# A change to a kernel

A Trainium2 kernel in raw Bass. Each change is traced through the code before it is run; then its result is given, and at the end why.

## The inputs

From the reference program:

~~~python
kernel_name = 'mk_prb_d1_jaxref_r8_d8fdde'
_drawn_inputs = setup_inputs
def setup_inputs(seed: int=0):
    np.random.seed(seed)
    _w = jnp.asarray
    def _L0_attn_setup():
        import jax, jax.numpy as jnp
        import numpy as np
        FEATS = 128
        HEAD = 16
        HEAD_DIM = FEATS // HEAD
        EPS = 1e-12
        def _l2norm(t):
            n = jnp.sqrt(jnp.sum(t * t, axis=-1, keepdims=True))
            return t / jnp.maximum(n, EPS)
        key = jax.random.key(seed)
        ks = jax.random.split(key, 10)
        s = 0.02
        inp = {'x': jax.random.normal(ks[0], (4, 256, FEATS), dtype=jnp.float32), 'Wq': jax.random.normal(ks[1], (FEATS, FEATS), dtype=jnp.float32) * s, 'bq': jnp.zeros((FEATS,), dtype=jnp.float32), 'Wk': jax.random.normal(ks[2], (FEATS, FEATS), dtype=jnp.float32) * s, 'bk': jnp.zeros((FEATS,), dtype=jnp.float32), 'Wv': jax.random.normal(ks[3], (FEATS, FEATS), dtype=jnp.float32) * s, 'bv': jnp.zeros((FEATS,), dtype=jnp.float32), 'Wo': jax.random.normal(ks[4], (FEATS, FEATS), dtype=jnp.float32) * s, 'bo': jnp.zeros((FEATS,), dtype=jnp.float32), 'm': jnp.full((HEAD,), 0.5, dtype=jnp.float32)}
        return inp
    _L0_attn_in = _L0_attn_setup()
    def _L0_ffn_setup():
        import jax, jax.numpy as jnp
        import numpy as np
        D_MODEL = 128
        HIDDEN = 512
        N_EXPERTS = 8
        TOP_K = 2
        key = jax.random.key(seed)
        k_x, k_r, k_w1, k_w2 = jax.random.split(key, 4)
        x = jax.random.normal(k_x, (2, 128, D_MODEL), dtype=jnp.float32)
        Wr = jax.random.normal(k_r, (D_MODEL, N_EXPERTS), dtype=jnp.float32) * 0.02
        W1 = jax.random.normal(k_w1, (N_EXPERTS, D_MODEL, HIDDEN), dtype=jnp.float32) * 0.02
        W2 = jax.random.normal(k_w2, (N_EXPERTS, HIDDEN, D_MODEL), dtype=jnp.float32) * 0.02
        return {'x': x, 'Wr': Wr, 'W1': W1, 'W2': W2}
    _L0_ffn_in = _L0_ffn_setup()
    _d = {'L0_attn_x': _L0_attn_in['x'], 'L0_attn_Wq': _L0_attn_in['Wq'], 'L0_attn_bq': _L0_attn_in['bq'], 'L0_attn_Wk': _L0_attn_in['Wk'], 'L0_attn_bk': _L0_attn_in['bk'], 'L0_attn_Wv': _L0_attn_in['Wv'], 'L0_attn_bv': _L0_attn_in['bv'], 'L0_attn_Wo': _L0_attn_in['Wo'], 'L0_attn_bo': _L0_attn_in['bo'], 'L0_attn_m': _L0_attn_in['m'], 'L0_ffn_Wr': _L0_ffn_in['Wr'], 'L0_ffn_W1': _L0_ffn_in['W1'], 'L0_ffn_W2': _L0_ffn_in['W2']}
    _x0 = _d['L0_attn_x']
    _d['L0_attn_x'] = jax.random.normal(jax.random.fold_in(jax.random.key(seed), 1), (32, 256, 128), dtype=_x0.dtype)
    del _x0
    return _d
def setup_inputs(seed=0):
    import zlib
    import numpy as np
    out = dict(_drawn_inputs(seed))
    spreads = {'L0_attn_bq': (0.0, 0.642),
     'L0_attn_bk': (0.0, 0.312),
     'L0_attn_bv': (0.0, 0.311),
     'L0_attn_bo': (0.0, 0.1),
     'L0_attn_m': (0.5, 0.6)}
    factors = {'L0_attn_Wk': 3.613, 'L0_attn_Wv': 3.775}
    for name, (base, spread) in spreads.items():
        noise = np.random.default_rng([zlib.crc32(name.encode()), seed]).standard_normal(out[name].shape)
        drawn = base * np.exp(spread * noise) if base else spread * noise
        out[name] = jnp.asarray(drawn.astype(out[name].dtype))
    for name, factor in factors.items():
        out[name] = (out[name] * factor).astype(out[name].dtype)
    return out
~~~

## The kernel

This version passes the check below. Parts that the changes do not touch are left out, as marked.

~~~python
from contextlib import ExitStack
import numpy as np
import concourse.bass as bass
from concourse import mybir
F32 = mybir.dt.float32
BF16 = mybir.dt.bfloat16
I32 = mybir.dt.int32
U32 = mybir.dt.uint32
ALU = mybir.AluOpType
ACT = mybir.ActivationFunctionType
AX = mybir.AxisListType
P = 128
NB, NT, F = 32, 256, 128
S = NT // P
TILES = NB * S
TOKENS = NB * NT
H, HD = 16, 8
E, HID = 8, 512
HC = HID // P
REGION = 8448
assert REGION >= TOKENS + P and REGION % 256 == 0
TOK, GAP = 2 * F, 2 * F + 1
ROW = 2 * F + 2
PAD_TOKEN = float(1 << 20)
FT = TOKENS // P + E
XCH = 4
U, U2 = 4, 8
# ... lines 28 to 36 left out
def wait(eng, sem, n):
    if not (isinstance(n, int) and n <= 0):
        eng.wait_ge(sem, n)
def fixed_first(eng, sem, n, *later):
    for value in later:
        if not isinstance(value, int):
            eng.compute_val(value)
    eng.wait_ge(sem, n)
def stage(u, i, r, lag, count, fn):
    if isinstance(i, int) and not 0 <= i - lag < count:
        return
    fn(i - lag, (r - lag) % u)
def block_kernel(nc, x, Wq, bq, Wk, bk, Wv, bv, Wo, bo, m, Wr, W1, W2, out):
    ctx = ExitStack()
    with ctx:
        def sb(name, shape, dt=F32):
            return ctx.enter_context(nc.sbuf_tensor(name, shape, dt))
        def sem(name):
            return ctx.enter_context(nc.semaphore(name))
        x_sb = sb("x_sb", [P, NB, S * F])
        w1_sb = sb("w1_sb", [P, E, HID])
        w2_sb = sb("w2_sb", [P, E, HC * F])
        wqk = sb("wqk", [P, 2 * F])
        wvr = sb("wvr", [P, F + E])
        wo = sb("wo", [P, F])
        ident = sb("ident", [P, P])
        head_scale = sb("head_scale", [P, F])
        tri = sb("tri", [P, P], BF16)
        ones = sb("ones", [P, P], BF16)
        region0 = sb("region0", [1, S, E], BF16)
        NBIAS = 2 * F + F + E + F
# ... lines 68 to 75 stand in the diff
        m_row = sb("m_row", [P, H])
        m_work = sb("m_work", [P, 4, H])
        rowi = sb("rowi", [P, 2], I32)
        coli = sb("coli", [P, 2, P], I32)
# ... lines 80 to 91 stand in the diff
        squares = sb("squares", [P, U, S * 2 * F])
        sumsq = sb("sumsq", [P, U, S * 2 * H])
        clamped = sb("clamped", [P, U, S * 2 * H])
        norm = sb("norm", [P, U, S * 2 * H])
# ... lines 96 to 103 left out
        topidx = sb("topidx", [P, U, S, E], U32)
        onehot = sb("onehot", [P, U, S, E], BF16)
        seen = sb("seen", [P, S, E], BF16)
        prefix1 = sb("prefix1", [P, U, S, E])
# ... lines 108 to 120 stand in the diff
        weight = sb("weight", [P, U2, 1])
        w1_now = sb("w1_now", [P, U2, HID])
        gT = sb("gT", [P, U2, P])
        hT = sb("hT", [P, U2, HID])
        orows = sb("orows", [P, U2, F])
        banks = [ctx.enter_context(nc.psum_tensor(f"bank{i}", [P, 512], F32)) for i in range(8)]
        turn_ps, vr_ps, kvT_ps, mat_ps, place_ps, o_ps = banks[0:6]
        qk_ps = banks[6:8]
        gT_ps, h_ps, y_ps = banks[0:2], banks[2:4], banks[4:6]
        rows_dram = nc.dram_tensor("rows_dram", (E * REGION + P, ROW), F32, kind="Internal").ap()
        x_loaded = [sem(f"x_loaded{c}") for c in range(NB // XCH)]
        w_loaded, bias_loaded, ffn_loaded = sem("w_loaded"), sem("bias_loaded"), sem("ffn_loaded")
        consts_pool, pool_chain = sem("consts_pool"), sem("pool_chain")
        dve_chain = sem("dve_chain")
        exp_m, sigmoid_m = sem("exp_m"), sem("sigmoid_m")
        bias_ready, scale_ready = sem("bias_ready"), sem("scale_ready")
        stats_ready, meanvar_ready, std_ready = sem("stats_ready"), sem("meanvar_ready"), sem("std_ready")
        rstd_ready, shift_ready = sem("rstd_ready"), sem("shift_ready")
        xn_ready = sem("xn_ready")
        xT_in_psum, xT_ready = sem("xT_in_psum"), sem("xT_ready")
        qk_in_psum, vr_in_psum = sem("qk_in_psum"), sem("vr_in_psum")
        q_ready, squares_ready, vr_ready = sem("q_ready"), sem("squares_ready"), sem("vr_ready")
        sumsq_ready, clamped_ready = sem("sumsq_ready"), sem("clamped_ready")
        norm_ready, rnorm_ready = sem("norm_ready"), sem("rnorm_ready")
        kn_ready, qn_ready = sem("kn_ready"), sem("qn_ready")
        qT_in_psum, qT_ready = sem("qT_in_psum"), sem("qT_ready")
        kvT_in_psum, kvT_ready = sem("kvT_in_psum"), sem("kvT_ready")
        mat_in_psum, mat_ready = sem("mat_in_psum"), sem("mat_ready")
        o_in_psum, sum_ready = sem("o_in_psum"), sem("sum_ready")
# ... lines 150 to 158 stand in the diff
        w1_staged = sem("w1_staged")
        gT_in_psum, gT_ready = sem("gT_in_psum"), sem("gT_ready")
        h_in_psum, hT_ready = sem("h_in_psum"), sem("hT_ready")
        y_in_psum, orows_ready = sem("y_in_psum"), sem("orows_ready")
        stored = [sem(f"stored{r}") for r in range(U2)]
# ... lines 164 to 167 left out
        def one(ap):
            return ap.rearrange("p a f -> p (a f)")
        def after_round(eng, sems, c, r, per_use):
            u = len(sems)
            if not (isinstance(c, int) and c < u):
                eng.wait_ge(sems[r], (c - r) // u * per_use)
        HEAD1, END1 = 12, NB + 10
        HEAD2, END2 = 8, FT + 3
        ctx.enter_context(nc.allow_low_precision(reason="row numbers are integers below 2^24"))
# ... lines 177 to 193 stand in the diff
                sp.wait_ge(scattered[r], 16 * S * (NB // U))
            sp.wait_ge(pads_written, 16 * (E + 1))
            def load_rows(j, r):
# ... lines 197 to 203 stand in the diff
                sp.wait_ge(stored[r], 16 * (FT // U2))
        @block.gpsimd
        def _(pool):
            G = nc.gpsimd
            G.memset(pad_rows[:], 0.0).then_inc(pool_chain, 1)
            G.memset(ident[:], 0.0)
            G.memset(tri[:], 1.0)
# ... lines 211 to 224 stand in the diff
            pool.wait_ge(pool_chain, 2)
            G.affine_select(out=ident[:], in_=ident[:], compare_op=ALU.not_equal, fill=1.0, base=0,
# ... lines 227 to 234 stand in the diff
                pool.wait_ge(sumsq_ready, c + 1)
                wait(pool, norm_ready, c - U + 1)
                G.tensor_scalar(clamped[:, r, :], sumsq[:, r, :], 1e-24, None, ALU.max).then_inc(clamped_ready, 1)
            def scale_q(c, r):
                pool.wait_ge(rnorm_ready, c + 1)
                pool.wait_ge(q_ready, c + 1)
                wait(pool, qT_in_psum, c - U + 1)
                G.tensor_tensor(qn[:, r, :].rearrange("p (s g d) -> p s g d", s=S, d=HD),
                                q_raw[:, r, :].rearrange("p (s g d) -> p s g d", s=S, d=HD),
                                rnorm[:, r, :, 0:H].unsqueeze(3).broadcast_to([P, S, H, HD]),
                                ALU.mult).then_inc(qn_ready, 1)
            def logit_gap(c, r):
                pool.wait_ge(top_ready, c + 1)
                G.tensor_tensor(info[:, bass.ds(c * S, S), 1], top8[:, r, :, 0], top8[:, r, :, 1],
                                ALU.subtract).then_inc(gap_ready, 1)
            def copy_info(c, r):
                pool.wait_ge(gap_ready, c + 1)
                after_round(pool, scattered, c, r, 16 * S)
                G.tensor_copy(rows[:, r, :, TOK:ROW], info[:, bass.ds(c * S, S), :]).then_inc(info_ready, 1)
# ... lines 254 to 272 stand in the diff
                pool.wait_ge(orows_ready, j + 1)
                pool.wait_ge(token_ready, j + 1)
                G.indirect_dma_start(
                    out_rows, bass.IndirectOffsetOnAxis(ap=token[:, r, :], axis=0),
                    orows[:, r, :], None, bounds_check=TOKENS - 1, oob_is_err=False).then_inc(stored[r], 16)
            def step2(i, r):
                stage(U2, i, r, 3, FT, store)
            steps(pool, U2, HEAD2, FT, END2, step2)
        @block.scalar
        def _(act):
            A = nc.scalar
            act.dma_start(m_row[:], m.partition_broadcast(P)).then_inc(bias_loaded, 16)
# ... lines 285 to 312 stand in the diff
                A.copy(xnT[:, r, :], turn_ps[:, 0:S * P]).then_inc(xT_ready, 1)
# ... lines 314 to 323 stand in the diff
                wait(act, topidx_ready, c - U + 1)
                A.copy(vr[:, r], vr_ps[:, 0:S * (F + E)].rearrange("p (s f) -> p s f", s=S)).then_inc(vr_ready, 1)
            def norms(c, r):
                act.wait_ge(clamped_ready, c + 1)
                wait(act, rnorm_ready, c - U + 1)
                A.activation(norm[:, r, :], clamped[:, r, :], ACT.Sqrt).then_inc(norm_ready, 1)
            def qT_copy(c, r):
                act.wait_ge(qT_in_psum, c + 1)
                wait(act, o_in_psum, c - U + 1)
# ... lines 333 to 355 stand in the diff
                wait(act, weight_ready, j - U2 + 1)
                A.activation(tanh_gap[:, r, :], grows[:, r, GAP:GAP + 1], ACT.Tanh, scale=0.5).then_inc(tanh_ready, 1)
            def gelu(j, r):
                act.wait_ge(h_in_psum, j + 1)
                wait(act, y_in_psum, j - U2 + 1)
                A.activation(hT[:, r, :], h_ps[r % 2][:], ACT.Gelu).then_inc(hT_ready, 1)
            def step2(i, r):
                stage(U2, i, r, 0, FT, tanh)
                stage(U2, i, r, 1, FT, gelu)
            steps(act, U2, HEAD2, FT, END2, step2)
        @block.vector
        def _(dve):
            V = nc.vector
            links = [0]
            def link(ins):
                links[0] += 1
                ins.then_inc(dve_chain, 1)
                dve.wait_ge(dve_chain, links[0])
# ... lines 374 to 388 stand in the diff
                dve.wait_ge(exp_m, 1)
                link(V.tensor_scalar(m_work[:, 1, :], m_work[:, 0, :], 1.0, None, ALU.add))
                V.reciprocal(m_work[:, 2, :], m_work[:, 1, :]).then_inc(sigmoid_m, 1)
            def scale_matrix():
                link(V.tensor_scalar(rowi[:, 1:2], rowi[:, 0:1], 3, None, ALU.arith_shift_right))
                link(V.tensor_scalar(coli[:, 1, :], coli[:, 0, :], 3, None, ALU.arith_shift_right))
                link(V.tensor_copy(rowf[:], rowi[:, 1:2]))
                link(V.tensor_scalar(same_head[:], coli[:, 1, :], rowf[:, 0:1], None, ALU.is_equal))
                dve.wait_ge(exp_m, 2)
                V.tensor_tensor(heads(head_scale[:]), heads(same_head[:]),
                                m_work[:, 3, :].unsqueeze(2).broadcast_to([P, H, HD]), ALU.mult).then_inc(scale_ready, 1)
            def statistics(c, r):
                if isinstance(c, int):
                    dve.wait_ge(x_loaded[c // XCH], 16)
                if isinstance(c, int) and c == HEAD1 - 1:
                    for n in range(HEAD1 // XCH, NB // XCH):
                        dve.wait_ge(x_loaded[n], 16)
                wait(dve, meanvar_ready, c - U + 1)
                for s in range(S):
# ... lines 408 to 427 stand in the diff
                V.tensor_reduce(sumsq[:, r, :], heads(squares[:, r, :]), AX.X, ALU.add).then_inc(sumsq_ready, 1)
            def top(c, r):
                fixed_first(dve, consts_pool, 3, c + 1, c - U + 1)
                dve.wait_ge(vr_ready, c + 1)
                wait(dve, gap_ready, c - U + 1)
                for s in range(S):
                    ins = V.max(top8[:, r, s, :], vr[:, r, s, F:F + E])
                ins.then_inc(top_ready, 1)
            def top_index(c, r):
                fixed_first(dve, consts_pool, 3, c + 1, c - U + 1)
                dve.wait_ge(top_ready, c + 1)
                wait(dve, onehot_ready, c - U + 1)
                for s in range(S):
                    ins = V.max_index(topidx[:, r, s, :], top8[:, r, s, :], vr[:, r, s, F:F + E])
                ins.then_inc(topidx_ready, 1)
            def one_hot(c, r):
                dve.wait_ge(topidx_ready, c + 1)
                wait(dve, seen_ready, c - U + 1)
                V.tensor_tensor(onehot[:, r], expert_no[:].unsqueeze(1).broadcast_to([P, S, E]),
                                topidx[:, r, :, 0:1].broadcast_to([P, S, E]), ALU.is_equal).then_inc(onehot_ready, 1)
            def mask_prefix(c, r):
                dve.wait_ge(prefix_in_psum, c + 1)
                wait(dve, place_ready, c - U + 1)
                V.tensor_tensor(prefix1[:, r], place_ps[:, 0:S * E].rearrange("p (s e) -> p s e", s=S),
                                onehot[:, r], ALU.mult).then_inc(prefix1_ready, 1)
                wait(dve, seen_ready, c)
                V.tensor_tensor(seen[:], seen[:], onehot[:, r], ALU.add).then_inc(seen_ready, 1)
            def find_place(c, r):
                dve.wait_ge(prefix1_ready, c + 1)
                after_round(dve, scattered, c, r, 16 * S)
                V.tensor_reduce(place[:, r, :], prefix1[:, r], AX.X, ALU.add).then_inc(place_ready, 1)
            def reciprocal_norms(c, r):
                dve.wait_ge(norm_ready, c + 1)
                wait(dve, qn_ready, c - U + 1)
                wait(dve, kn_ready, c - U + 1)
# ... lines 463 to 469 stand in the diff
                                rnorm[:, r, :, H:2 * H].unsqueeze(3).broadcast_to([P, S, H, HD]),
                                ALU.mult).then_inc(kn_ready, 1)
            def mask_kvT(c, r):
                dve.wait_ge(kvT_in_psum, c + 1)
                wait(dve, mat_in_psum, c - U + 1)
                V.tensor_tensor(kvT[:, r, :], kvT_ps[:, 0:F], head_scale[:], ALU.mult).then_inc(kvT_ready, 1)
            def add_attention(c, r):
                dve.wait_ge(o_in_psum, c + 1)
                dve.wait_ge(info_ready, c + 1)
                V.tensor_tensor(rows[:, r, :, F:2 * F], o_ps[:, 0:S * F].rearrange("p (s f) -> p s f", s=S),
                                one(x_sb[:, bass.ds(c, 1), :]).rearrange("p (s f) -> p s f", s=S), ALU.add
# ... lines 481 to 534 stand in the diff
                dve.wait_ge(gT_in_psum, j + 1)
                wait(dve, h_in_psum, j - U2 + 1)
                V.tensor_copy(gT[:, r, :], gT_ps[r % 2][:, 0:P]).then_inc(gT_ready, 1)
# ... lines 538 to 541 left out
            def weight_of(j, r):
                dve.wait_ge(tanh_ready, j + 1)
                wait(dve, orows_ready, j - U2 + 1)
                V.tensor_scalar(weight[:, r, :], tanh_gap[:, r, :], 0.5, 0.5, ALU.mult, ALU.add
                                ).then_inc(weight_ready, 1)
            def finish(j, r):
# ... lines 548 to 550 left out
                V.scalar_tensor_tensor(out=orows[:, r, :], in0=y_ps[r % 2][:, 0:F], scalar=weight[:, r, :],
                                       in1=grows[:, r, F:2 * F], op0=ALU.mult, op1=ALU.add
                                       ).then_inc(orows_ready, 1)
            def step2(i, r):
                stage(U2, i, r, 0, FT, gT_copy)
                stage(U2, i, r, 0, FT, stage_w1)
                stage(U2, i, r, 1, FT, weight_of)
                stage(U2, i, r, 2, FT, finish)
                stage(U2, i, r, 0, FT, token_of)
            steps(dve, U2, HEAD2, FT, END2, step2)
# ... lines 561 to 583 stand in the diff
                    o = vr_ps[:, s * (F + E):(s + 1) * (F + E)]
                    T.matmul(o, ones[0:3, :], bias_parts[:, 2 * F:3 * F + E], start=True, stop=False)
                    ins = T.matmul(o, xnT[:, r, s * P:(s + 1) * P], wvr[:], start=False, stop=True)
                ins.then_inc(vr_in_psum, 1)
                wait(pe, kn_ready, c - 1)
                for s in range(S):
                    o = qk_ps[r % 2][:, s * 2 * F:(s + 1) * 2 * F]
                    T.matmul(o, ones[0:3, :], bias_parts[:, 0:2 * F], start=True, stop=False)
                    ins = T.matmul(o, xnT[:, r, s * P:(s + 1) * P], wqk[:], start=False, stop=True)
                ins.then_inc(qk_in_psum, 1)
            def earlier_tokens(last):
                T.matmul(place_ps[:, 0:S * E], ones[0:1, :], region0[0:1], start=True, stop=False)
                for s in range(S):
                    ins = T.matmul(place_ps[:, 0:S * E], ones[:], seen[:, s:s + 1, :].broadcast_to([P, S, E]),
                                   start=False, stop=last and s == S - 1)
                return ins
            def prefixes(c, r):
# ... lines 601 to 604 left out
                T.matmul(place_ps[:, E:2 * E], ones[:], onehot[:, r, 0, :], start=False, stop=False)
                T.matmul(place_ps[:, 0:S * E], tri[:], onehot[:, r], start=False, stop=True
                         ).then_inc(prefix_in_psum, 1)
            def kv_product(c, r):
# ... lines 609 to 611 left out
                for s in range(S):
                    ins = T.matmul(kvT_ps[:, 0:F], vr[:, r, s, 0:F], kn[:, r, s * F:(s + 1) * F],
                                   start=(s == 0), stop=(s == S - 1))
                ins.then_inc(kvT_in_psum, 1)
            def with_wo(c, r):
                pe.wait_ge(kvT_ready, c + 1)
                wait(pe, mat_ready, c)
                T.matmul(mat_ps[:, 0:F], kvT[:, r, :], wo[:], start=True, stop=True).then_inc(mat_in_psum, 1)
            def attend(c, r):
                pe.wait_ge(qT_ready, c + 1)
                pe.wait_ge(mat_ready, c + 1)
                wait(pe, sum_ready, c)
                T.matmul(o_ps[:, 0:S * F], ones[0:3, :], out_bias2[:].rearrange("p s f -> p (s f)"),
                         start=True, stop=False)
                for s in range(S):
                    ins = T.matmul(o_ps[:, s * F:(s + 1) * F], qnT[:, r, s * P:(s + 1) * P], mat[:, r, :],
# ... lines 628 to 644 stand in the diff
            pe.wait_ge(qT_ready, NB)
            pe.wait_ge(kvT_ready, NB)
            pe.wait_ge(mat_ready, NB)
            pe.wait_ge(sum_ready, NB)
            def g_transpose(j, r):
                pe.wait_ge(g_loaded[r], (j - r) // U2 * 16 + 16)
                wait(pe, gT_ready, j - 1)
                T.transpose(gT_ps[r % 2][:, 0:P], grows[:, r, 0:F], ident[:]).then_inc(gT_in_psum, 1)
            def up(j, r):
                pe.wait_ge(gT_ready, j + 1)
                pe.wait_ge(w1_staged, j + 1)
                wait(pe, hT_ready, j - 1)
                for n in range(HC):
                    ins = T.matmul(h_ps[r % 2][:, n * P:(n + 1) * P], w1_now[:, r, n * P:(n + 1) * P],
# ... lines 659 to 665 stand in the diff
                    ins = T.matmul(y_ps[r % 2][:, 0:F], hT[:, r, n * P:(n + 1) * P],
                                   one(w2_sb[:, bass.ds(e, 1), n * F:(n + 1) * F]),
                                   start=(n == 0), stop=(n == HC - 1))
                ins.then_inc(y_in_psum, 1)
            def step2(i, r):
                stage(U2, i, r, 0, FT, g_transpose)
                stage(U2, i, r, 1, FT, up)
                stage(U2, i, r, 2, FT, down)
            steps(pe, U2, HEAD2, FT, END2, step2)
# ... lines 675 to 695 left out
~~~

## The check

Each version is built for the chip and then run in the instruction-level simulator with its race detector on. The run must end, and the outputs must be finite and agree with the reference within bounds. A version can fail by a data race, a semaphore race, a deadlock, NaN or inf, wrong values, a read of memory that it has not written, or a refusal by the build. The simulator fills memory that was never written with NaN and refuses most reads of bytes that still belong to an earlier tile.

## Change 1, to the kernel above

~~~diff
--- before.py
+++ after.py
@@ -68,8 +68,7 @@
         bias3 = sb("bias3", [3, NBIAS])
         rest3 = sb("rest3", [3, 2, NBIAS])
         part3 = sb("part3", [3, 2, NBIAS], BF16)
-        pick3 = sb("pick3", [3, 3])
-        sum3 = sb("sum3", [3, 2, NBIAS])
+        below = sb("below", [3, 2])
         bias_parts = sb("bias_parts", [3, NBIAS], BF16)
         out_bias2 = sb("out_bias2", [3, S, F], BF16)
         expert_no = sb("expert_no", [P, E])
@@ -80,12 +79,15 @@
         rowf = sb("rowf", [P, 1])
         same_head = sb("same_head", [P, P])
         eps = sb("eps", [P, 1])
+        tile_no = sb("tile_no", [P, 1])
+        first_tile = sb("first_tile", [P, E])
+        ones8 = sb("ones8", [P, E])
         rstd = sb("rstd", [P, TILES])
         shift = sb("shift", [P, TILES])
         info = sb("info", [P, TILES, 2])
         stats = sb("stats", [P, U, S, 6])
         meanvar = sb("meanvar", [P, U, S, 2])
-        std = sb("std", [P, U, S])
+        std = sb("std", [P, U * S])
         xn = sb("xn", [P, U, S * F])
         xnT = sb("xnT", [P, U, S * P])
         q_raw = sb("q_raw", [P, U, S * F])
@@ -108,13 +110,12 @@
         place = sb("place", [P, U, S], I32)
         rows = sb("rows", [P, U, S, ROW])
         pad_rows = sb("pad_rows", [P, ROW])
-        te = sb("te", [1, 6, E])
-        te_i = sb("te_i", [1, 3, E], I32)
-        tile_no = sb("tile_no", [1, FT])
-        reached = sb("reached", [1, 2, FT, E])
-        tj = sb("tj", [1, 3, FT])
-        tile_expert = sb("tile_expert", [1, FT], I32)
-        tile_row = sb("tile_row", [1, FT], I32)
+        ends_i = sb("ends_i", [1, E], I32)
+        up_i = sb("up_i", [P, 2, E], I32)
+        tiles = sb("tiles", [P, 3, E])
+        reached = sb("reached", [P, 2, E])
+        entry = sb("entry", [P, 5])
+        table = sb("table", [1, 2, P], I32)
         grows = sb("grows", [P, U2, ROW])
         token = sb("token", [P, U2, 1], I32)
         tanh_gap = sb("tanh_gap", [P, U2, 1])
@@ -150,9 +151,10 @@
         top_ready, topidx_ready, gap_ready = sem("top_ready"), sem("topidx_ready"), sem("gap_ready")
         onehot_ready, seen_ready = sem("onehot_ready"), sem("seen_ready")
         prefix_in_psum, prefix1_ready, place_ready = sem("prefix_in_psum"), sem("prefix1_ready"), sem("place_ready")
-        info_ready, rown_ready = sem("info_ready"), sem("rown_ready")
+        info_ready, rown_ready, rown2_ready = sem("info_ready"), sem("rown_ready"), sem("rown2_ready")
         scattered = [sem(f"scattered{r}") for r in range(U)]
-        ends_in_psum, ends_ready, table_ready = sem("ends_in_psum"), sem("ends_ready"), sem("table_ready")
+        ends_in_psum, ends_ready = sem("ends_in_psum"), sem("ends_ready")
+        entries_ready, table_in_psum, table_ready = sem("entries_ready"), sem("table_in_psum"), sem("table_ready")
         pads_written = sem("pads_written")
         g_loaded = [sem(f"g_loaded{r}") for r in range(U2)]
         token_ready, tanh_ready, weight_ready = sem("token_ready"), sem("tanh_ready"), sem("weight_ready")
@@ -177,17 +179,23 @@
         block = ctx.enter_context(nc.Block())
         @block.sync
         def _(sp):
-            for c in range(NB // XCH):
+            def load_x(c):
                 b = slice(c * XCH, (c + 1) * XCH)
                 sp.dma_start(x_sb[:, b, :], x_dram[:, b, :]).then_inc(x_loaded[c], 16)
+            load_x(0)
+            for dst, src in ((wvr[:, 0:F], Wv), (wvr[:, F:F + E], Wr), (wqk[:, 0:F], Wq), (wqk[:, F:2 * F], Wk),
+                             (wo[:], Wo)):
+                sp.dma_start(dst, src).then_inc(w_loaded, 16)
+            for c in range(1, NB // XCH):
+                load_x(c)
             sp.dma_start(w1_sb[:], W1.rearrange("e d h -> d e h")).then_inc(ffn_loaded, 16)
             sp.dma_start(w2_sb[:].rearrange("p e (c d) -> p e c d", c=HC),
                          W2.rearrange("e (c p) d -> p e c d", p=P)).then_inc(ffn_loaded, 16)
             sp.wait_ge(consts_pool, 1)
             sp.dma_start(rows_dram[E * REGION:E * REGION + P, :], pad_rows[:]).then_inc(pads_written, 16)
             sp.wait_ge(ends_ready, 1)
-            for e in range(E):
-                end = sp.value_load(te_i[0:1, 2, e:e + 1], min_val=0, max_val=E * REGION)
+            ends = [sp.value_load(ends_i[0:1, e:e + 1], min_val=0, max_val=E * REGION) for e in range(E)]
+            for end in ends:
                 sp.dma_start(rows_dram[bass.ds(end, P), :], pad_rows[:]).then_inc(pads_written, 16)
             sp.wait_ge(table_ready, 1)
             for r in range(U):
@@ -197,7 +205,7 @@
                 wait(sp, orows_ready, j - U2 + 1)
                 wait(sp, token_ready, j - U2 + 1)
                 wait(sp, gT_in_psum, j - U2 + 1)
-                row = sp.value_load(tile_row[0:1, bass.ds(j, 1)], min_val=0, max_val=E * REGION)
+                row = sp.value_load(table[0:1, 1, bass.ds(j, 1)], min_val=0, max_val=E * REGION)
                 sp.dma_start(grows[:, r, :], rows_dram[bass.ds(row, P), :]).then_inc(g_loaded[r], 16)
             steps(sp, U2, HEAD2, FT, FT, load_rows)
             for r in range(U2):
@@ -211,14 +219,16 @@
             G.memset(ones[:], 1.0)
             G.memset(seen[:], 0.0)
             G.memset(eps[:], 1e-5)
-            G.memset(pick3[:], 0.0).then_inc(pool_chain, 1)
+            G.memset(ones8[:], 1.0)
+            G.memset(below[:], -1.0).then_inc(pool_chain, 1)
             pool.wait_ge(pool_chain, 1)
             G.memset(pad_rows[:, TOK:TOK + 1], PAD_TOKEN).then_inc(consts_pool, 1)
             def iota(dst, pattern, lane):
                 return G.iota(dst, pattern, base=0, channel_multiplier=lane, allow_small_or_imprecise_dtypes=True)
             iota(region0[0:1], [[0, S], [REGION, E]], 0)
             iota(expert_no[:], [[1, E]], 0)
-            iota(tile_no[0:1, :], [[1, FT]], 0)
+            iota(tile_no[:], [[0, 1]], 1)
+            iota(first_tile[:], [[REGION // P, E]], 0)
             iota(info[:, :, 0], [[NT, NB], [1, S]], S)
             iota(rowi[:, 0:1], [[0, 1]], 1)
             iota(coli[:, 0, :], [[1, P]], 0).then_inc(consts_pool, 1)
@@ -227,8 +237,8 @@
                             pattern=[[-1, P]], channel_multiplier=1)
             G.affine_select(out=tri[:], in_=tri[:], compare_op=ALU.is_gt, fill=0.0, base=0,
                             pattern=[[1, P]], channel_multiplier=-1)
-            G.affine_select(out=pick3[:], in_=pick3[:], compare_op=ALU.not_equal, fill=1.0, base=0,
-                            pattern=[[-1, 3]], channel_multiplier=1).then_inc(consts_pool, 1)
+            G.affine_select(out=below[:], in_=below[:], compare_op=ALU.is_gt, fill=0.0, base=0,
+                            pattern=[[-1, 2]], channel_multiplier=1).then_inc(consts_pool, 1)
             pool.wait_ge(consts_pool, 3)
             def clamp(c, r):
                 fixed_first(pool, consts_pool, 3, c + 1, c - U + 1)
@@ -254,19 +264,22 @@
             def scatter(c, r):
                 fixed_first(pool, consts_pool, 3, c + 1)
                 pool.wait_ge(rown_ready, c + 1)
+                pool.wait_ge(rown2_ready, c + 1)
                 pool.wait_ge(sum_ready, c + 1)
                 pool.wait_ge(place_ready, c + 1)
                 pool.wait_ge(info_ready, c + 1)
-                for s in range(S):
-                    G.indirect_dma_start(
-                        rows_dram, bass.IndirectOffsetOnAxis(ap=place[:, r, s:s + 1], axis=0),
-                        rows[:, r, s, :], None).then_inc(scattered[r], 16)
+                scatter_tile(c, r, 0)
+            def scatter_tile(c, r, s):
+                G.indirect_dma_start(
+                    rows_dram, bass.IndirectOffsetOnAxis(ap=place[:, r, s:s + 1], axis=0),
+                    rows[:, r, s, :], None).then_inc(scattered[r], 16)
             def step1(i, r):
+                stage(U, i, r, 8, NB, scale_q)
                 stage(U, i, r, 10, NB, scatter)
+                stage(U, i, r, 7, NB, clamp)
+                stage(U, i, r, 10, NB, lambda c, q: scatter_tile(c, q, 1))
+                stage(U, i, r, 7, NB, logit_gap)
                 stage(U, i, r, 8, NB, copy_info)
-                stage(U, i, r, 6, NB, logit_gap)
-                stage(U, i, r, 5, NB, clamp)
-                stage(U, i, r, 6, NB, scale_q)
             steps(pool, U, HEAD1, NB, END1, step1)
             def store(j, r):
                 fixed_first(pool, table_ready, 1, j + 1)
@@ -285,28 +298,28 @@
             for n, b in enumerate((bq, bk, bv)):
                 act.dma_start(bias3[:, n * F:(n + 1) * F], b.partition_broadcast(3)).then_inc(bias_loaded, 16)
             act.dma_start(bias3[:, NBIAS - F:NBIAS], bo.partition_broadcast(3)).then_inc(bias_loaded, 16)
-            for dst, src in ((wqk[:, 0:F], Wq), (wqk[:, F:2 * F], Wk), (wvr[:, 0:F], Wv), (wvr[:, F:F + E], Wr),
-                             (wo[:], Wo)):
-                act.dma_start(dst, src).then_inc(w_loaded, 16)
             act.wait_ge(bias_loaded, 16 * 5)
             A.activation(m_work[:, 0, :], m_row[:], ACT.Exp, scale=-1.0).then_inc(exp_m, 1)
             act.wait_ge(sigmoid_m, 1)
             A.activation(m_work[:, 3, :], m_work[:, 2, :], ACT.Exp, scale=-float(np.log(NT))).then_inc(exp_m, 1)
             act.wait_ge(consts_pool, 3)
             def std_of(c, r):
+                if r != U - 1:
+                    return
                 act.wait_ge(meanvar_ready, c + 1)
-                wait(act, rstd_ready, c - U + 1)
-                A.activation(std[:, r, :], meanvar[:, r, :, 1], ACT.Sqrt, bias=eps[:, 0:1]).then_inc(std_ready, 1)
+                wait(act, rstd_ready, (c - r) // U)
+                A.activation(std[:], meanvar[:].rearrange("p u s t -> p (u s) t")[:, :, 1], ACT.Sqrt,
+                             bias=eps[:, 0:1]).then_inc(std_ready, 1)
             def normalised(dst, c, s):
                 t = bass.ds(c * S + s, 1)
                 return A.activation(dst, one(x_sb[:, bass.ds(c, 1), s * F:(s + 1) * F]), ACT.Identity,
                                     bias=shift[:, t], scale=rstd[:, t])
-            def normalise(c, r):
-                act.wait_ge(shift_ready, c + 1)
-                wait(act, xT_in_psum, c - U + 1)
-                for s in range(S):
-                    ins = normalised(xn[:, r, s * F:(s + 1) * F], c, s)
-                ins.then_inc(xn_ready, 1)
+            def normalise(s):
+                def of_batch(c, r):
+                    act.wait_ge(shift_ready, (c - r) // U + 1)
+                    wait(act, xT_in_psum, c - U + 1)
+                    normalised(xn[:, r, s * F:(s + 1) * F], c, s).then_inc(xn_ready, 1)
+                return of_batch
             def xT_copy(c, r):
                 act.wait_ge(xT_in_psum, c + 1)
                 wait(act, vr_in_psum, c - U + 1)
@@ -314,10 +327,10 @@
             def take_qk(c, r):
                 act.wait_ge(qk_in_psum, c + 1)
                 wait(act, qn_ready, c - U + 1)
+                wait(act, sumsq_ready, c - U + 1)
+                A.activation(squares[:, r, :], qk_ps[r % 2][:], ACT.Square).then_inc(squares_ready, 1)
                 A.copy(q_raw[:, r, :].rearrange("p (s f) -> p s f", s=S),
                        qk_ps[r % 2][:].rearrange("p (s f) -> p s f", s=S)[:, :, 0:F]).then_inc(q_ready, 1)
-                wait(act, sumsq_ready, c - U + 1)
-                A.activation(squares[:, r, :], qk_ps[r % 2][:], ACT.Square).then_inc(squares_ready, 1)
             def take_vr(c, r):
                 act.wait_ge(vr_in_psum, c + 1)
                 wait(act, kvT_in_psum, c - U + 1)
@@ -333,23 +346,22 @@
                 A.copy(qnT[:, r, :], turn_ps[:, 0:S * P]).then_inc(qT_ready, 1)
             def mat_copy(c, r):
                 act.wait_ge(mat_in_psum, c + 1)
-                wait(act, o_in_psum, c - U + 1)
+                wait(act, o_in_psum, c - U + 2)
                 A.copy(mat[:, r, :], mat_ps[:, 0:F]).then_inc(mat_ready, 1)
             def row_features(c, r):
                 act.wait_ge(info_ready, c + 1)
-                for s in range(S):
-                    ins = normalised(rows[:, r, s, 0:F], c, s)
-                ins.then_inc(rown_ready, 1)
+                normalised(rows[:, r, 0, 0:F], c, 0).then_inc(rown_ready, 1)
             def step1(i, r):
-                stage(U, i, r, 3, NB, xT_copy)
-                stage(U, i, r, 1, NB, std_of)
-                stage(U, i, r, 6, NB, norms)
+                stage(U, i, r, 9, NB, mat_copy)
+                stage(U, i, r, 7, NB, take_qk)
+                stage(U, i, r, 6, NB, take_vr)
+                stage(U, i, r, 4, NB, normalise(0))
                 stage(U, i, r, 9, NB, row_features)
-                stage(U, i, r, 7, NB, qT_copy)
-                stage(U, i, r, 2, NB, normalise)
-                stage(U, i, r, 8, NB, mat_copy)
-                stage(U, i, r, 4, NB, take_qk)
-                stage(U, i, r, 4, NB, take_vr)
+                stage(U, i, r, 5, NB, xT_copy)
+                stage(U, i, r, 7, NB, norms)
+                stage(U, i, r, 4, NB, normalise(1))
+                stage(U, i, r, 8, NB, qT_copy)
+                stage(U, i, r, 0, NB, std_of)
             steps(act, U, HEAD1, NB, END1, step1)
             def tanh(j, r):
                 act.wait_ge(g_loaded[r], (j - r) // U2 * 16 + 16)
@@ -374,15 +386,13 @@
             def split_biases():
                 dve.wait_ge(bias_loaded, 16 * 5)
                 link(V.memset(bias3[:, 3 * F:3 * F + E], 0.0))
-                link(V.tensor_copy(part3[:, 0, :], bias3[:]))
-                link(V.tensor_tensor(rest3[:, 0, :], bias3[:], part3[:, 0, :], ALU.subtract))
-                link(V.tensor_copy(part3[:, 1, :], rest3[:, 0, :]))
-                link(V.tensor_tensor(rest3[:, 1, :], rest3[:, 0, :], part3[:, 1, :], ALU.subtract))
-                link(V.tensor_scalar(sum3[:, 0, :], part3[:, 0, :], pick3[:, 0:1], None, ALU.mult))
-                link(V.scalar_tensor_tensor(out=sum3[:, 1, :], in0=part3[:, 1, :], scalar=pick3[:, 1:2],
-                                            in1=sum3[:, 0, :], op0=ALU.mult, op1=ALU.add))
-                link(V.scalar_tensor_tensor(out=bias_parts[:], in0=rest3[:, 1, :], scalar=pick3[:, 2:3],
-                                            in1=sum3[:, 1, :], op0=ALU.mult, op1=ALU.add))
+                rest = bias3[:]
+                for n in range(2):
+                    link(V.tensor_copy(part3[:, n, :], rest))
+                    link(V.scalar_tensor_tensor(out=rest3[:, n, :], in0=part3[:, n, :], scalar=below[:, n:n + 1],
+                                                in1=rest, op0=ALU.mult, op1=ALU.add))
+                    rest = rest3[:, n, :]
+                link(V.tensor_copy(bias_parts[:], rest))
                 V.tensor_copy(out_bias2[:], bias_parts[:, NBIAS - F:NBIAS].unsqueeze(1).broadcast_to([3, S, F])
                               ).then_inc(bias_ready, 1)
             def sigmoid_of_m():
@@ -408,20 +418,27 @@
                     ins = V.bn_stats(stats[:, r, s, :], one(x_sb[:, bass.ds(c, 1), s * F:(s + 1) * F]))
                 ins.then_inc(stats_ready, 1)
             def aggregate(c, r):
-                fixed_first(dve, x_loaded[0], 16, c + 1, c - U + 1)
+                fixed_first(dve, x_loaded[0], 16, c + 1, (c - r) // U)
                 dve.wait_ge(stats_ready, c + 1)
-                wait(dve, shift_ready, c - U + 1)
+                wait(dve, shift_ready, (c - r) // U)
                 for s in range(S):
                     ins = V.bn_aggr(meanvar[:, r, s, :], stats[:, r, s, :])
                 ins.then_inc(meanvar_ready, 1)
-            def rstd_of(c, r):
-                dve.wait_ge(std_ready, c + 1)
-                V.reciprocal(rstd[:, bass.ds(c * S, S)], std[:, r, :]).then_inc(rstd_ready, 1)
-            def shift_of(c, r):
-                dve.wait_ge(rstd_ready, c + 1)
-                V.scalar_tensor_tensor(out=shift[:, bass.ds(c * S, S)], in0=meanvar[:, r, :, 0], scalar=-1.0,
-                                       in1=rstd[:, bass.ds(c * S, S)], op0=ALU.mult, op1=ALU.mult
+            def scale_and_shift(c, r):
+                if r != U - 1:
+                    return
+                dve.wait_ge(std_ready, (c - r) // U + 1)
+                t = bass.ds((c - r) * S, U * S)
+                V.reciprocal(rstd[:, t], std[:]).then_inc(rstd_ready, 1)
+                dve.wait_ge(rstd_ready, (c - r) // U + 1)
+                V.scalar_tensor_tensor(out=shift[:, t], in0=meanvar[:].rearrange("p u s t -> p (u s) t")[:, :, 0],
+                                       scalar=-1.0, in1=rstd[:, t], op0=ALU.mult, op1=ALU.mult
                                        ).then_inc(shift_ready, 1)
+            def row_features(c, r):
+                dve.wait_ge(info_ready, c + 1)
+                t = bass.ds(c * S + 1, 1)
+                V.tensor_scalar(rows[:, r, 1, 0:F], one(x_sb[:, bass.ds(c, 1), F:2 * F]), rstd[:, t], shift[:, t],
+                                ALU.mult, ALU.add).then_inc(rown2_ready, 1)
             def sum_squares(c, r):
                 dve.wait_ge(squares_ready, c + 1)
                 wait(dve, clamped_ready, c - U + 1)
@@ -463,7 +480,7 @@
                 V.reciprocal(rnorm[:, r].rearrange("p s h -> p (s h)"), norm[:, r, :]).then_inc(rnorm_ready, 1)
             def scale_k(c, r):
                 dve.wait_ge(rnorm_ready, c + 1)
-                dve.wait_ge(squares_ready, c + 1)
+                dve.wait_ge(q_ready, c + 1)
                 wait(dve, kvT_in_psum, c - U + 1)
                 V.tensor_tensor(kn[:, r, :].rearrange("p (s g d) -> p s g d", s=S, d=HD),
                                 qk_ps[r % 2][:].rearrange("p (s g d) -> p s g d", s=S, d=HD)[:, :, H:2 * H, :],
@@ -481,54 +498,59 @@
                                 ).then_inc(sum_ready, 1)
             def list_ends():
                 dve.wait_ge(ends_in_psum, 1)
-                link(V.tensor_copy(te[0:1, 0, :], place_ps[0:1, 0:E]))
-                V.tensor_copy(te_i[0:1, 2, :], te[0:1, 0, :]).then_inc(ends_ready, 1)
-                link(V.tensor_tensor(te[0:1, 1, :], te[0:1, 0, :], region0[0:1, 0, :], ALU.subtract))
-                link(V.tensor_scalar(te_i[0:1, 0, :], te[0:1, 1, :], float(P - 1), None, ALU.add))
-                link(V.tensor_scalar(te_i[0:1, 1, :], te_i[0:1, 0, :], P.bit_length() - 1, None, ALU.arith_shift_right))
-                link(V.tensor_copy(te[0:1, 2, :], te_i[0:1, 1, :]))
-                link(V.memset(te[0:1, 3, :], 1.0))
-                link(V.tensor_tensor_scan(te[0:1, 4, :], te[0:1, 3, :], te[0:1, 2, :], 0.0, ALU.mult, ALU.add))
-                link(V.tensor_scalar(te[0:1, 5, :], te[0:1, 2, :], -float(P), float(REGION), ALU.mult, ALU.add))
-                link(V.tensor_tensor(reached[0:1, 0], tile_no[0:1, :].unsqueeze(2).broadcast_to([1, FT, E]),
-                                     te[0:1, 4, :].unsqueeze(1).broadcast_to([1, FT, E]), ALU.is_ge))
-                link(V.tensor_reduce(tj[0:1, 0, :], reached[0:1, 0], AX.X, ALU.add))
-                link(V.tensor_tensor(reached[0:1, 1], reached[0:1, 0],
-                                     te[0:1, 5, :].unsqueeze(1).broadcast_to([1, FT, E]), ALU.mult))
-                link(V.tensor_reduce(tj[0:1, 1, :], reached[0:1, 1], AX.X, ALU.add))
-                link(V.scalar_tensor_tensor(out=tj[0:1, 2, :], in0=tile_no[0:1, :], scalar=float(P),
-                                            in1=tj[0:1, 1, :], op0=ALU.mult, op1=ALU.add))
-                link(V.tensor_scalar(tile_expert[0:1, :], tj[0:1, 0, :], float(E - 1), None, ALU.min))
-                V.tensor_scalar(tile_row[0:1, :], tj[0:1, 2, :], float(E * REGION), None, ALU.min
-                                ).then_inc(table_ready, 1)
+                V.tensor_copy(ends_i[:], place_ps[0:1, 0:E]).then_inc(ends_ready, 1)
+            def tile_table():
+                dve.wait_ge(ends_in_psum, 1)
+                link(V.tensor_scalar(up_i[:, 0, :], place_ps[:, 0:E], float(P - 1), None, ALU.add))
+                link(V.tensor_scalar(up_i[:, 1, :], up_i[:, 0, :], P.bit_length() - 1, None, ALU.arith_shift_right))
+                link(V.tensor_tensor(tiles[:, 0, :], up_i[:, 1, :], first_tile[:], ALU.subtract))
+                V.tensor_scalar(tiles[:, 2, :], tiles[:, 0, :], -float(P), float(REGION), ALU.mult, ALU.add)
+                link(V.tensor_tensor_scan(tiles[:, 1, :], ones8[:], tiles[:, 0, :], 0.0, ALU.mult, ALU.add))
+                link(V.tensor_scalar(reached[:, 0, :], tiles[:, 1, :], tile_no[:], None, ALU.is_le))
+                V.tensor_reduce(entry[:, 0:1], reached[:, 0, :], AX.X, ALU.add)
+                link(V.tensor_tensor(reached[:, 1, :], reached[:, 0, :], tiles[:, 2, :], ALU.mult))
+                link(V.tensor_reduce(entry[:, 1:2], reached[:, 1, :], AX.X, ALU.add))
+                link(V.scalar_tensor_tensor(out=entry[:, 2:3], in0=tile_no[:], scalar=float(P), in1=entry[:, 1:2],
+                                            op0=ALU.mult, op1=ALU.add))
+                V.tensor_scalar(entry[:, 3:4], entry[:, 0:1], float(E - 1), None, ALU.min)
+                V.tensor_scalar(entry[:, 4:5], entry[:, 2:3], float(E * REGION), None, ALU.min
+                                ).then_inc(entries_ready, 1)
+            def table_copy():
+                dve.wait_ge(table_in_psum, 1)
+                V.tensor_copy(table[:], place_ps[0:1, 0:2 * P].rearrange("p (a b) -> p a b", a=2)
+                              ).then_inc(table_ready, 1)
             def step1(i, r):
-                if isinstance(i, int) and i == 1:
+                if isinstance(i, int) and i == U:
                     dve.wait_ge(consts_pool, 3)
+                    split_biases()
+                if isinstance(i, int) and i == U + 1:
+                    scale_matrix()
+                stage(U, i, r, 10, NB, add_attention)
+                stage(U, i, r, 0, NB, statistics)
+                stage(U, i, r, 7, NB, sum_squares)
+                stage(U, i, r, 6, NB, top)
+                stage(U, i, r, 9, NB, row_features)
+                stage(U, i, r, 6, NB, top_index)
+                stage(U, i, r, 0, NB, aggregate)
+                stage(U, i, r, 6, NB, one_hot)
+                if isinstance(i, int) and i == U - 1:
                     sigmoid_of_m()
-                if isinstance(i, int) and i == 3:
-                    split_biases()
-                if isinstance(i, int) and i == 4:
-                    scale_matrix()
-                stage(U, i, r, 6, NB, reciprocal_norms)
-                stage(U, i, r, 7, NB, mask_prefix)
-                stage(U, i, r, 1, NB, rstd_of)
-                stage(U, i, r, 6, NB, scale_k)
-                stage(U, i, r, 7, NB, find_place)
-                stage(U, i, r, 1, NB, shift_of)
-                stage(U, i, r, 5, NB, top)
-                stage(U, i, r, 7, NB, mask_kvT)
-                stage(U, i, r, 5, NB, top_index)
-                stage(U, i, r, 0, NB, statistics)
-                stage(U, i, r, 5, NB, one_hot)
-                stage(U, i, r, 5, NB, sum_squares)
-                stage(U, i, r, 0, NB, aggregate)
-                stage(U, i, r, 9, NB, add_attention)
-                if isinstance(i, int) and i == NB + 7:
+                stage(U, i, r, 6, NB, mask_prefix)
+                stage(U, i, r, 8, NB, mask_kvT)
+                stage(U, i, r, 7, NB, reciprocal_norms)
+                stage(U, i, r, 7, NB, scale_k)
+                stage(U, i, r, 6, NB, find_place)
+                stage(U, i, r, 0, NB, scale_and_shift)
+                if isinstance(i, int) and i == NB + 6:
                     list_ends()
+                if isinstance(i, int) and i == NB + 8:
+                    tile_table()
+                if isinstance(i, int) and i == NB + 9:
+                    table_copy()
             steps(dve, U, HEAD1, NB, END1, step1)
             dve.wait_ge(ffn_loaded, 32)
             def stage_w1(j, r):
-                e = dve.value_load(tile_expert[0:1, bass.ds(j, 1)], min_val=0, max_val=E - 1)
+                e = dve.value_load(table[0:1, 0, bass.ds(j, 1)], min_val=0, max_val=E - 1)
                 wait(dve, h_in_psum, j - U2 + 1)
                 V.tensor_copy(w1_now[:, r, :], one(w1_sb[:, bass.ds(e, 1), :])).then_inc(w1_staged, 1)
             def gT_copy(j, r):
@@ -561,23 +583,23 @@
         @block.tensor
         def _(pe):
             T = nc.tensor
-            pe.wait_ge(w_loaded, 16 * 5)
             pe.wait_ge(consts_pool, 3)
             def transposes(c, r):
-                pe.wait_ge(xn_ready, c + 1)
-                wait(pe, qT_ready, c - 4)
+                pe.wait_ge(xn_ready, S * c + S)
+                wait(pe, qT_ready, c - 3)
                 for s in range(S):
                     ins = T.transpose(turn_ps[:, s * P:(s + 1) * P], xn[:, r, s * F:(s + 1) * F], ident[:])
                 ins.then_inc(xT_in_psum, 1)
             def q_transposes(c, r):
                 pe.wait_ge(qn_ready, c + 1)
-                pe.wait_ge(xT_ready, c + 5 if not isinstance(c, int) else min(c + 5, NB))
+                pe.wait_ge(xT_ready, c + 4 if not isinstance(c, int) else min(c + 4, NB))
                 for s in range(S):
                     ins = T.transpose(turn_ps[:, s * P:(s + 1) * P], qn[:, r, s * F:(s + 1) * F], ident[:])
                 ins.then_inc(qT_in_psum, 1)
             def project(c, r):
                 if isinstance(c, int) and c == 0:
                     pe.wait_ge(bias_ready, 1)
+                    pe.wait_ge(w_loaded, 16 * 5)
                 pe.wait_ge(xT_ready, c + 1)
                 wait(pe, vr_ready, c)
                 for s in range(S):
@@ -628,17 +650,23 @@
                                    start=False, stop=(s == S - 1))
                 ins.then_inc(o_in_psum, 1)
             def step1(i, r):
-                stage(U, i, r, 3, NB, transposes)
-                stage(U, i, r, 7, NB, prefixes)
-                stage(U, i, r, 7, NB, kv_product)
-                stage(U, i, r, 9, NB, attend)
-                stage(U, i, r, 7, NB, q_transposes)
-                stage(U, i, r, 8, NB, with_wo)
-                stage(U, i, r, 4, NB, project)
-                if isinstance(i, int) and i == NB + 7:
+                if isinstance(i, int) and i == NB + 6:
                     pe.wait_ge(seen_ready, NB)
                     pe.wait_ge(prefix1_ready, NB)
                     earlier_tokens(True).then_inc(ends_in_psum, 1)
+                stage(U, i, r, 6, NB, project)
+                stage(U, i, r, 5, NB, transposes)
+                stage(U, i, r, 6, NB, prefixes)
+                stage(U, i, r, 8, NB, kv_product)
+                stage(U, i, r, 8, NB, q_transposes)
+                stage(U, i, r, 9, NB, attend)
+                stage(U, i, r, 8, NB, with_wo)
+                if isinstance(i, int) and i == NB + 9:
+                    pe.wait_ge(entries_ready, 1)
+                    for n in range(2):
+                        ins = T.matmul(place_ps[0:1, n * P:(n + 1) * P], entry[:, 3 + n:4 + n], ident[:],
+                                       start=True, stop=True)
+                    ins.then_inc(table_in_psum, 1)
             steps(pe, U, HEAD1, NB, END1, step1)
             pe.wait_ge(table_ready, 1)
             pe.wait_ge(ffn_loaded, 32)
@@ -659,7 +687,7 @@
                                    gT[:, r, :], start=True, stop=True)
                 ins.then_inc(h_in_psum, 1)
             def down(j, r):
-                e = pe.value_load(tile_expert[0:1, bass.ds(j, 1)], min_val=0, max_val=E - 1)
+                e = pe.value_load(table[0:1, 0, bass.ds(j, 1)], min_val=0, max_val=E - 1)
                 pe.wait_ge(hT_ready, j + 1)
                 wait(pe, orows_ready, j - 1)
                 for n in range(HC):
~~~

### Trace

1. Hunks in order.
   - Constants: `pick3`/`sum3` become `below [3,2]`, and `tile_no`, `first_tile`, `ones8` are added on P partitions.
   - `std` becomes [P, U*S]; `ends_i`, `up_i`, `tiles`, `entry`, `table` replace `te`, `tj`, `tile_expert`, `tile_row`.
   - Semaphores `rown2_ready`, `entries_ready`, `table_in_psum` are added.
   - SP: weight loads move here; ends are loaded in a list; rows come from `table`.
   - Pool: new memsets and iotas, a split scatter, new lags.
   - Act: `std_of` once per four batches, `normalise(s)` split, Square before the q copy, `mat_copy` bound c-U+2, new order.
   - DVE: new bias split, `scale_and_shift`, half of the row features, `tile_table`, new order.
   - PE: new bounds on `turn_ps`, new order, and a table matmul into `place_ps`.

2. Bias split. `below` is -1 where p - n > 0, else 0. Column 0 is (0,-1,-1) and column 1 is (0,0,-1). After n=0, rows 1 and 2 hold bias minus its bf16 part; after n=1, row 2 loses its second part too. The bf16 cast then gives high, middle and low parts in rows 0, 1 and 2, and each step is linked through `dve_chain`. `below` is read at i==4, after `consts_pool` 3, whose third increment is on the affine_select that writes it. Values and order hold.

3. Statistics groups. For c=0..3, `aggregate` waits for `shift_ready` 0. At c=3 `std_of` waits for `meanvar_ready` 4 and writes 8 columns; DVE waits for `std_ready` 1, then `rstd_ready` 1, then writes `shift`. For c=13, `aggregate` waits for `shift_ready` 3, so groups 0 to 2 are consumed before `meanvar` slot 1 is rewritten. For c=31, `std_of` waits for `rstd_ready` 7. `normalise` of c=28 waits for `shift_ready` 8. `xn_ready` rises twice per batch and `S*c+S` matches. The start is not circular: act needs `sigmoid_m`, which DVE issues at i==3 before `scale_and_shift`.

4. Does DVE `row_features` see `rstd` and `shift` landed? The Trainium skill warns (VectorE page) that DVE order alone does not make a read of a just-written scalar safe. `info_ready` c+1 comes after `top`, after `vr_ready`, after `normalise`, after `shift_ready` of that group, so a semaphore chain exists. `rows[:, r, 1, 0:F]` is covered by `rown2_ready` before the scatter; `scatter_tile(c, q, 1)` follows those waits on the same Pool queue. Two increments of 16 match `16 * S`.

5. Can `find_place(c)` deadlock on the scatter of c-4? At DVE step c+6, `add_attention(c-4)` and `sum_squares(c-1)` precede it, so Pool's `scatter(c-4)` and the `clamp(c-1)` in front of tile 1 can proceed. Act's `take_qk(c-1)` needs PE `project(c-1)` of step c+5. No cycle appears.

6. Table. Every partition of `place_ps` holds the ends, because `ones` sums over partitions. `(end+127)>>7` minus 66e gives the tiles per expert; the scan, the `is_le` count and the offset sum repeat the old arithmetic. The table matmul waits for `entries_ready`, after the DVE reads of `place_ps`. The second `start=True` clears bits, not data (PSUM page of the Trainium skill), so the first 128 columns survive. `table` has 128 entries per row, and FT is 72. `down` and `load_rows` read it after `table_ready`, and so does `stage_w1`, behind `gT_copy`'s wait for `gT_in_psum`, which PE raises after its own wait for `table_ready`.

7. `qk_ps`: Square and then the q copy, with `scale_k` waiting for `q_ready`, so act is done with the bank. `project(c)` waits for `kn_ready` c-1, which covers both readers of the bank two batches back. `w_loaded` is awaited at project 0, the first weight user.

8. `turn_ps` is one bank shared by `transposes` (lag 5), `q_transposes` (lag 8) and their act copies. Steady state on PE: T(c), Q(c-3), T(c+1). T(c) waits for `qT_ready` c-3, which is the copy of Q(c-4). Q(c) waits for `xT_ready` c+4, which is the copy of T(c+3). Middle trip i=20: T(15) waits for 12, Q(12) waits for 16. This alternation is sound while a T separates two Qs.

9. In the tail, T(31) runs at i=36 with Q(28). From Q(29) on, Q follows Q with no T between them, and `min(c + 4, NB)` stays at 32. The question is what orders Q(c) after `qT_copy(c-1)`. For Q(29) at i=37, PE first issues `prefixes(31)`, which reads `onehot` 31. That comes from `top(31)`, which needs `take_vr(31)`, an act instruction of step 37, after `qT_copy(28)` of step 36. Its own wait lines are left out, but some wait on that data must be there. Q(29) closes.

10. Q(30), at i=38, must follow `qT_copy(29)`, act's last working instruction in step 37. PE waits before it:
    - `attend(28)` at i=37 gives `qT_ready` 29 and `mat_ready` 29. The latter is `mat_copy(28)`, the first act instruction of step 37.
    - `with_wo(29)` gives `kvT_ready` 30 and `mat_ready` 29.
    - `earlier_tokens(True)` is behind `seen_ready` and `prefix1_ready` 32, which reach back to `take_vr(31)`, act step 37, before the copy.
    - `kv_product(30)` needs kn 30, from `norms(30)`. Its three wait lines are left out; its data are `vr`, `kn` and `kvT_ps`, none of which comes from `qT_copy`.
    - Q(30) itself waits for `qn_ready` 31 and `xT_ready` 32. `scale_q(30)` waits for `rnorm_ready` 31, `q_ready` 31 and `qT_in_psum` 27. `norms(30)` is issued in act step 37 ahead of `qT_copy(29)`.

11. Could Pool or DVE carry a later act event? Pool before `scale_q(30)` has finished step 37: scatter(27) needs `rown_ready` 28 from act step 36; clamp(30), logit_gap(30) and copy_info(29) reach act only through `take_qk(30)` and earlier work. DVE before `reciprocal_norms(30)` and `scale_k(30)` reaches `take_vr(31)`, `take_qk(30)` and `norms(30)`. All of these precede `qT_copy(29)`. `attend(29)`, which waits for `qT_ready` 30, now stands after `q_transposes` in the PE list.

12. Before the change, `attend(c-2)` stood ahead of Q(c) and waited for `mat_ready` c-1, whose `mat_copy(c-2)` followed `qT_copy(c-1)` on act. Both orders are now reversed: `mat_copy` is first on act, and `attend` comes after Q. Q(31) against `qT_copy(30)` at i=39 is open in the same way: `attend(29)` of i=38 waits for `qT_ready` 30 and `mat_ready` 30, both before `qT_copy(30)`.

13. The access pair is a PE write and a ScalarE read of the same bytes of bank 0. The PSUM page of the Trainium skill states that such accesses in one bank and quadrant must be guarded by semaphores. The copy would often finish in time, since the reciprocal, the q scaling and the transpose lie between, so the numbers may well be right; the order is still missing.

14. Weighing: values, counts and progress hold in the printed lines. The open pair is Q(30) against `qT_copy(29)`, with Q(31) against `qT_copy(30)` behind it. The forecast is a data race on `turn_ps` in the tail. The remaining doubt is a wait in the omitted lines of `kv_product`.

Verdict before the run: it fails with a data race (chance of passing: 27 in 100).

### Result

The version failed with a data race.

~~~text
PsumBankConflict: PSUM bank conflict (core 0): PE WRITE(bank0) and the earlier Activation READ(bank0) both use PSUM bank 0, partitions 0-31, and nothing orders them: the earlier instruction is Activation instruction #324 and engine PE is only synchronized with Activation instructions through #323.
Prior Instruction I-1770 : ACT TensorCopy wait:S[o_in_psum]>=26 out=[dt.float32@qnT_set+256:[[1024, 128], [1, 256]]] in=[dt.float32@bank0_set:[[512, 128], [1, 256]]]  update:S[qT_ready]++1
Current Instruction I-4122 :  PE Matmult wait:S[xT_ready]>=32 out=[dt.float32@bank0_set:[[512, 128], [1, 128]]] in=[dt.float32@ident_set:[[128, 128], [1, 128]], dt.float32@qn_set+512:[[1024, 128], [1, 128]]] start_tensor_calc=True stop_tensor_calc=True is_transpose=True tile_size=(128, 128) tile_position=(0, 0) 
~~~

## Trying a fix

Step 10 found it. Activation's `S[o_in_psum]>=26` and `qnT_set+256` mark `qT_copy(29)`; PE's `S[xT_ready]>=32` and `qn_set+512` mark `q_transposes(30)`. PE reaches only Activation #323, one short of #324. Waiting for `qT_ready` c inside `q_transposes` supplies the order, for 31 also.

~~~diff
--- before.py
+++ after.py
@@ -594,4 +594,5 @@
                 pe.wait_ge(qn_ready, c + 1)
                 pe.wait_ge(xT_ready, c + 4 if not isinstance(c, int) else min(c + 4, NB))
+                wait(pe, qT_ready, c)
                 for s in range(S):
                     ins = T.transpose(turn_ps[:, s * P:(s + 1) * P], qn[:, r, s * F:(s + 1) * F], ident[:])
~~~

`qT_ready` reaches 30 only with `qT_copy(29)`, so Q(30) follows that read, and Q(31) follows `qT_copy(30)`. While T still runs, `transposes(c + 3)` waits for the same count earlier in the trip, so no cycle is added there. In the tail that copy needs only PE work of earlier trips. The next increment depends on Q(c) itself, so the count is safe. The remaining risk is a second fault in the table or the left-out waits. Chance of passing: 87 in 100.

The patched version passed the check.

The run confirms that `wait(pe, qT_ready, c)` removes the reported conflict and that the build ends with right values; the patched version was not run on a chip. It cures the fault. While `transposes(c + 3)` still runs, it waits for the same count earlier in the trip, so the new wait adds order only in the tail. There PE can no longer write `turn_ps` during the previous copy, an overlap that was never allowed. The rest of the change stays.

## Why change 1 failed

The rule that decides the case, in the message and in step 13, is that a TensorE write and a ScalarE read of one bank and quadrant must be ordered.

In the passing kernel `attend(c-2)`, ahead of `q_transposes(c)`, waited for `mat_copy(c-2)`, which followed `qT_copy(c-1)` on ACT. The new ACT list puts that `mat_copy` first.

A chip is exposed too: overlap raises `PSUM_COLLISION` and mostly spoils the read. Whether they overlap in time there is not run.

The trace in hindsight. Steps 8 to 11 decided it, and step 10 named the exact pair. Step 12 is false in one point: the order of the two in the PE list is reversed, but the lag of `q_transposes` changes too, from 7 to 8, so `attend(c-2)` still runs ahead of `q_transposes(c)`, one trip earlier, as step 10 has it for `attend(28)`. Only the order on ACT is reversed for this pair.

Step 9 closed `q_transposes(29)` on left-out wait lines of `prefixes`; that the report names batch 30 agrees. Step 10 left the omitted waits of `kv_product` open; the message settles that nothing there orders PE after `qT_copy(29)`. The same gap for `q_transposes(31)` against `qT_copy(30)`, step 12, was not reached by the failing run, and the wait of the patched version covers it. Step 13's remark that the numbers may be right is not run.

To carry over. When lags and list order are changed around a PSUM bank shared by two producers, check the drain trips where one producer has ended: a clamped bound such as `min(c + 4, NB)` orders nothing new there, and an unrelated wait may have been the only protection.
